# A change to a kernel

A Trainium2 kernel in raw Bass. Each change is traced through the code before it is run; then its result is given, and at the end why.

## The inputs

From the reference program:

~~~python
kernel_name = 'mk_conv_seq_d4_conv_nchw512_r2_6983b7'
~~~

The reference program's inputs, by name, type and shape:

~~~text
x: float32 [8, 256, 32, 32]
L0_conv_w_proj: float32 [256, 768]
L0_conv_b_proj: float32 [768]
L0_conv_w_out: float32 [256, 256]
L0_conv_b_out: float32 [256]
L1_conv_gn_w: float32 [256]
L1_conv_gn_b: float32 [256]
L1_conv_wq: float32 [256, 256]
L1_conv_bq: float32 [256]
L1_conv_wk: float32 [256, 256]
L1_conv_bk: float32 [256]
L1_conv_wv: float32 [256, 256]
L1_conv_bv: float32 [256]
L1_conv_wo: float32 [256, 256]
L1_conv_bo: float32 [256]
L2_conv_f_w: float32 [256, 256]
L2_conv_f_b: float32 [256]
L2_conv_g_w: float32 [256, 256]
L2_conv_g_b: float32 [256]
L2_conv_h_w: float32 [256, 256]
L2_conv_h_b: float32 [256]
L2_conv_o_w: float32 [256, 256]
L2_conv_o_b: float32 [256]
L3_conv_w_qk: float32 [256, 256]
L3_conv_b_qk: float32 [256]
L3_conv_w_v: float32 [256, 256]
L3_conv_b_v: float32 [256]
L3_conv_mix_weight: float32 [2, 32]
L3_conv_w_out: float32 [256, 256]
L3_conv_bn_weight: float32 [256]
L3_conv_bn_bias: float32 [256]
~~~

## The kernel

This version passes the check below. Parts that the changes do not touch are left out, as marked.

~~~python
from contextlib import ExitStack
import concourse.bass as bass
from concourse import mybir
F32 = mybir.dt.float32
F32R = mybir.dt.float32r
ALU = mybir.AluOpType
ACT = mybir.ActivationFunctionType
X = mybir.AxisListType.X
P = 128
B = 8
C = 256
N = 1024
CT = C // P
NT = N // P
HALF = N // 2
HEADS = 8
D = C // HEADS
G = P // D
NG = HEADS // G
# ... lines 20 to 45 stand in the diff
        s += [("s", layer, it) for it in range(NT)]
        s += [("v", layer, 0), ("v", layer, 1), ("m", layer)]
        for n in range(NT):
            s += [("st", layer, n)]
            s += [("pv", layer, n - 1)] if n else []
            s += [("den", layer, 0)] if n == NT // 2 else []
        s += [("pv", layer, NT - 1), ("den", layer, 1)]
# ... lines 53 to 65 stand in the diff
        s += [("qk_hi", layer, t, ct) for t in range(2) for ct in range(CT)]
        s += [("v_hi", layer, 0), ("v_hi", layer, 1)]
        for n in range(NT):
            s += [("exp_hi", layer, n), ("exp", layer, n)]
            s += [("pv_out", layer, 0)] if n == NT // 2 else []
        s += [("pv_out", layer, 1)]
    s += [("x3_hi", 0), ("x3_hi", 1), ("kt_exp", 0), ("kt_exp", 1), ("mix_exp",), ("g_hi", 0), ("g_hi", 1),
# ... lines 73 to 91 stand in the diff
        s += [("gn", k) for k in range(4)] if layer == 1 else []
        s += [("var", layer), ("newton", layer, 0), ("newton", layer, 1), ("newton", layer, 2)]
        s += [("scale", layer), ("offset", layer), ("shift", layer)] if layer == 1 else [("shift", layer)]
        for ct in range(CT):
# ... lines 96 to 109 left out
    s += [("mix", k) for k in range(4)] + [("mix_sum",), ("mix_rec",), ("mix_pi",)]
    s += [("g_lo", 0), ("g_lo", 1), ("smt_lo", 0), ("smt_lo", 1)]
# ... lines 112 to 118 stand in the diff
    def __init__(self, names):
        assert len(set(names)) == len(names)
        self.names, self.count, self.place = names, len(names), {n: k + 1 for k, n in enumerate(names)}
    def at(self, b, *name):
        return (b + 1) * self.count + self.place[name]
# ... lines 124 to 127 left out
    def one(self, *name):
        assert self.todo.pop(0) == name, name
        return 1
def last_reader(name):
    kind, rest = name[0], name[1:]
# ... lines 133 to 139 stand in the diff
        "kt": ("vector", "kt_in", *rest), "qv": ("vector", "qv_in"), "mt": ("vector", "kbar"),
        "g": ("vector", "g_lo", CT - 1), "smt": ("vector", "smt_lo", *rest), "z": ("scalar", "z_kept", *rest),
    }[kind]
def conv_seq_kernel(nc, x, L0_w_proj, L0_b_proj, L0_w_out, L0_b_out, L1_gn_w, L1_gn_b, L1_wq, L1_bq,
                    L1_wk, L1_bk, L1_wv, L1_bv, L1_wo, L1_bo, L2_f_w, L2_f_b, L2_g_w, L2_g_b, L2_h_w,
# ... lines 145 to 151 stand in the diff
    def leaver(b, *name):
        k = place[name]
        former = tiles[k - SLOTS] if k >= SLOTS else [n for n in tiles if slot(*n) == k][-1]
# ... lines 155 to 163 left out
    with ExitStack() as ctx:
        def sb(name, shape, dt=F32):
            return ctx.enter_context(nc.sbuf_tensor(name, shape, dt))
        def sem(name):
            return ctx.enter_context(nc.semaphore(name))
        def share(*uses):
            made = {}
            for use in uses[:-1]:
                with ExitStack() as short:
                    for name, shape, dt in use:
                        made[name] = short.enter_context(nc.sbuf_tensor(name, shape, dt))
            for name, shape, dt in uses[-1]:
                made[name] = sb(name, shape, dt)
            return made
        w0h = sb("w0h", [P, CT, 3, C], F32R)
        w0l = sb("w0l", [P, CT, 3, C], F32R)
        wo0h = sb("wo0h", [P, CT, C], F32R)
        wo0l = sb("wo0l", [P, CT, C], F32R)
# ... lines 182 to 184 left out
        ident = sb("ident", [P, P])
        ones = sb("ones", [P, P])
        ones_r = sb("ones_r", [P, P], F32R)
        gn_avg = sb("gn_avg", [P, P])
        heads_mask = sb("heads_mask", [P, P])
        mix_own = sb("mix_own", [P, P])
# ... lines 191 to 196 stand in the diff
        small = sb("small", [P, 128])
# ... lines 198 to 209 stand in the diff
        stage, p0, qk_r = shared["stage"], shared["p0"], shared["qk_r"]
        shared = share([("vh", [P, NT, C], F32R), ("vl", [P, NT, C], F32R), ("ph", [P, 2, N], F32R),
                        ("pl", [P, 2, N], F32R), ("p12", [P, 2, N], F32), ("tmp", [P, N], F32),
# ... lines 213 to 222 left out
        zin, xin3, fin, stack = (shared[n] for n in ("zin", "xin3", "fin", "stack"))
        tile = [ctx.enter_context(nc.psum_tensor(f"tile{k}", [P, N], F32)) for k in range(SLOTS)]
        pv = ctx.enter_context(nc.psum_tensor("pv", [P, N], F32))
        names = ["bq0", "bk0", "bv0", "bo0", "gnw", "gnb", "bq1", "bk1", "bv1", "bo1", "bq2", "bk2",
                 "bv2", "bo2", "b3", "bnw", "bnb", "bvo1", "bvo2", "scale", "shift", "bnscale", "bnshift"]
        def col(name, ct=None):
            k = 2 * names.index(name)
            return cols[:, k:k + 2] if ct is None else cols[:, k + ct:k + ct + 1]
# ... lines 231 to 242 left out
        weights_in = sem("weights_in"); vectors_in = sem("vectors_in"); consts_made = sem("consts_made")
        setup_tensor = sem("setup_tensor"); setup_scalar = sem("setup_scalar"); setup_vector = sem("setup_vector")
        tensor_done = sem("tensor_done"); scalar_done = sem("scalar_done")
# ... lines 246 to 256 stand in the diff
        block = ctx.enter_context(nc.Block())
        @block.sync
        def _(sp):
# ... lines 260 to 265 left out
            sp.dma_start(x_in[:], x_v[0]).then_inc(x_loaded, 16)
# ... lines 267 to 270 left out
            for name, v in (("bo0", L0_b_out), ("gnw", L1_gn_w), ("gnb", L1_gn_b), ("bq1", L1_bq),
                            ("bk1", L1_bk), ("bv1", L1_bv), ("bo1", L1_bo), ("bq2", L2_f_b), ("bk2", L2_g_b),
                            ("bv2", L2_h_b), ("bo2", L2_o_b), ("b3", L3_b_qk), ("bnw", L3_bn_w), ("bnb", L3_bn_b)):
                sp.dma_start(col(name), v.rearrange("(t p) -> p t", p=P)).then_inc(vectors_in, 16)
            for h in range(G):
                sp.dma_start(mixcol[D * h:D * h + D, :], L3_mix.rearrange("m d -> d m")).then_inc(vectors_in, 16)
            for k, v in enumerate((L3_b_qk, L3_b_v)):
                sp.dma_start(b3row[:, k * C:(k + 1) * C],
                             v.rearrange("(a n) -> a n", a=1).broadcast_to((P, C))).then_inc(vectors_in, 16)
            sp.wait_ge(setup_scalar, 19)
            sp.dma_start(w3f_dram, w3f[:]).then_inc(w3_kept, 16)
            sp.dma_start(wo3_dram, wo3[:]).then_inc(w3_kept, 16)
            sp.wait_ge(w3_kept, 32)
# ... lines 284 to 298 stand in the diff
                sp.dma_start(wo3[:], wo3_dram).then_inc(w3_back, 16)
                if not last:
                    sp.dma_start(x_in[:], x_v[b + 1]).then_inc(x_loaded, 16)
                sp.wait_ge(vector_done, vector.at(b, "x", 2, 1, 1))
                sp.dma_start(x3_dram[b], act[:]).then_inc(x3_stored, 16)
                sp.wait_ge(scalar_done, scalar.at(b, "z_kept", CT - 1))
                sp.dma_start(z_dram[b], zbuf[:]).then_inc(z_stored, 16)
# ... lines 306 to 308 left out
            sp.wait_ge(x3_stored, 16 * B)
# ... lines 310 to 325 left out
        def _(pool):
            pe = nc.gpsimd
            made = 0
            def note(ins):
                nonlocal made
                made += 1
                ins.then_inc(consts_made, 1)
                pool.wait_ge(consts_made, made)
# ... lines 334 to 344 left out
            for m, w in ((gn_avg, 8), (heads_mask, D)):
                v = m[:].rearrange("p (a w) -> p a w", w=w)
                note(pe.affine_select(out=v, in_=v, compare_op=ALU.is_ge, fill=0.0, base=0,
# ... lines 348 to 364 stand in the diff
                a5 = act[:].rearrange("p t (y c s) -> p t y c s", y=2 * POOLED, s=2)
                r5 = row_sum[:].rearrange("p t (y s) c -> p t y s c", s=2)
                x4 = xp[:].rearrange("p t (y c) -> p t y c", y=POOLED)
                pool.wait_ge(vector_done, vector.at(b, "x", 2, 1, 1))
                for k in range(5):
                    if k:
                        pool.wait_ge(pool_done, gps.at(b, "pool", k - 1, CT - 1))
# ... lines 372 to 382 left out
        def _(act_e):
            sc = nc.scalar
            ID = ACT.Identity
            def tile_wait(b, *name):
                act_e.wait_ge(tensor_done, tensor.at(b, *name))
                return tile[slot(*name)][:]
            act_e.wait_ge(weights_in, 16 * 13)
            w0 = stage[:, 0:3 * U].rearrange("p (t h s d) -> p t s h d", t=CT, h=HEADS, s=3)
            for ct in range(CT):
                for s in range(3):
# ... lines 393 to 399 stand in the diff
            for k, dst in enumerate((flat(wqk[1, "q", "h"]), flat(wqk[1, "k", "h"]), acc0[:, 0, 0:U],
                                     flat(wqk[2, "q", "h"]), flat(wqk[2, "k", "h"]), acc0[:, 1, 0:U],
                                     flat(w3h), None, flat(wo3))):
                act_e.wait_ge(setup_tensor, k + 1)
                src = tile[k % SLOTS][:, 0:U]
                src3 = src.rearrange("p (t n) -> p t n", t=CT)
                if k == 7:
                    sc.activation(w3f[:, :, C:], src3, ID).then_inc(setup_scalar, 1)
                else:
                    sc.activation(dst, src, ID).then_inc(setup_scalar, 1)
                if k == 6:
                    sc.activation(w3f[:, :, 0:C], src3, ID).then_inc(setup_scalar, 1)
            for k in range(2):
                act_e.wait_ge(setup_tensor, 10 + k)
                sc.activation(flat(wqk[1 + k, "v", "h"]), tile[k][:, 0:U], ID).then_inc(setup_scalar, 1)
            sc.activation(pairs[:, 46:47], ones[:, 0:1], ID).then_inc(scalar_done, scalar.count)
            with act_e.Fori(0, B) as b:
                scalar.start()
                act_e.wait_ge(x_loaded, 16 * b + 16)
                act_e.wait_ge(z_stored, 16 * b)
                act_e.wait_ge(x3_stored, 16 * b)
                act_e.wait_ge(pool_done, gps.before(b, "pool", 4, CT - 1))
                act_e.wait_ge(tensor_done, tensor.before(b, "z", CT - 1))
                for ct in range(CT):
                    sc.activation(xh[:, ct, :], x_in[:, ct, :], ID).then_inc(scalar_done, scalar.one("x_hi", ct))
# ... lines 425 to 472 stand in the diff
                        act_e.wait_ge(vector_done, vector.at(b, "x", 1, 1, 1))
                        for ct in range(CT):
                            sc.activation(side[:, 0, ct, :], act[:, ct, :], ID
                                          ).then_inc(scalar_done, scalar.one("feat_hi", ct))
                    act_e.wait_ge(vector_done, vector.at(b, "var", layer))
                    sc.activation(vln, veps, ACT.Ln).then_inc(scalar_done, scalar.one("ln", layer))
                    act_e.wait_ge(scalar_done, scalar.at(b, "ln", layer))
                    sc.activation(y0, vln, ACT.Exp, scale=-0.5).then_inc(scalar_done, scalar.one("inv_std", layer))
                    act_e.wait_ge(vector_done, vector.at(b, "shift", layer))
# ... lines 482 to 484 left out
                    for t in range(2):
                        for ct in range(CT):
                            sc.activation(qk_r[:, t, 0, ct, :], tile_wait(b, "qk", layer, t, ct), ID,
                                          bias=col(f"b{'qk'[t]}{layer}", ct)
# ... lines 489 to 493 left out
                        act_e.wait_ge(tensor_done, tensor.at(b, "pv", layer, 4 * half + 3))
# ... lines 495 to 500 left out
                            act_e.wait_ge(tensor_done, tensor.at(b, "pv", layer, n - 2))
# ... lines 502 to 543 left out
        def _(dve):
            ve = nc.vector
            TT, STT, TS = ve.tensor_tensor, ve.scalar_tensor_tensor, ve.tensor_scalar
# ... lines 547 to 555 left out
            for k, hi, lo in ((0, wqk[1, "q", "h"], wqk[1, "q", "l"]), (1, wqk[1, "k", "h"], wqk[1, "k", "l"]),
# ... lines 557 to 559 left out
                TT(flat(lo), tile[k % SLOTS][:, 0:U], f(flat(hi)), ALU.subtract).then_inc(setup_vector, 1)
            for k in range(2):
                dve.wait_ge(setup_scalar, 20 + k)
                TT(flat(wqk[1 + k, "v", "l"]), tile[k][:, 0:U], f(flat(wqk[1 + k, "v", "h"])), ALU.subtract
                   ).then_inc(setup_vector, 1)
            dve.wait_ge(setup_tensor, 12)
            dve.wait_ge(vectors_in, 16 * NVEC)
            for k in range(2):
                TT(col(f"bvo{k + 1}"), pv[:, 2 * k:2 * k + 2], col(f"bo{k + 1}"), ALU.add).then_inc(setup_vector, 1)
            for m in range(2):
# ... lines 570 to 575 stand in the diff
                vector.start()
                def own(*step):
                    dve.wait_ge(vector_done, vector.at(b, *step))
                def tile_wait(*name):
                    dve.wait_ge(tensor_done, tensor.at(b, *name))
                    return tile[slot(*name)]
                def scalar_wait(*step):
                    dve.wait_ge(scalar_done, scalar.at(b, *step))
                dve.wait_ge(tensor_done, tensor.before(b, "z", CT - 1))
                for ct in range(CT):
                    scalar_wait("x_hi", ct)
                    TT(xl[:, ct, :], x_in[:, ct, :], f(xh[:, ct, :]), ALU.subtract
                       ).then_inc(vector_done, vector.one("x_lo", ct))
                def qk0_lo(t, g):
                    scalar_wait("qk0_hi", t, g)
                    STT(qk_r[:, t, 1, g, :], tile[slot("qk0", t, g)][:], col(("bq0", "bk0")[t], g),
                        f(qk_r[:, t, 0, g, :]), ALU.add, ALU.subtract).then_inc(vector_done, vector.one("qk0_lo", t, g))
                def max0(g, h, it):
                    t = tile_wait("s0", g, h, it)
                    ve.tensor_reduce(maxima[:, h * NT + it:h * NT + it + 1], t[:], X, ALU.max
                                     ).then_inc(vector_done, vector.one("max0", g, h, it))
                def negate(key, heads, last):
# ... lines 598 to 600 left out
                    TS(hi, m3, -1.0, None, ALU.mult).then_inc(vector_done, vector.one("neg_hi", *key))
                    own("neg_hi", *key)
                    ve.tensor_copy(negmax[:, 0:heads, 0, :], f(hi)).then_inc(vector_done, vector.one("neg_copy", *key))
                    STT(negmax[:, 0:heads, 1, :], m3, -1.0, f(hi), ALU.mult, ALU.subtract
                        ).then_inc(vector_done, vector.one("neg_lo", *key))
                def spread(dst, src):
                    return TT(dst.rearrange("p (t n) -> p t n", t=NT),
                              src.rearrange("p (a n) -> p a n", a=1).broadcast_to((NMAX, NT, P)),
                              mask8[:].rearrange("p (t a) -> p t a", a=1).broadcast_to((NMAX, NT, P)), ALU.mult)
                def add0(g, jt, h):
                    scalar_wait("exp0", g, jt, h)
# ... lines 612 to 637 stand in the diff
                    for h in range(G):
# ... lines 639 to 661 stand in the diff
                            ve.bn_stats(stats[:, ct, k, :], act[:, ct, k * HALF:(k + 1) * HALF]
                                        ).then_inc(vector_done, vector.one("stat", layer, 2 * ct + k))
                    own("stat", layer, 3)
                    ve.memset(pairs[:, 45:46], 0.0)
# ... lines 666 to 672 stand in the diff
                            TT(side[:, 1, ct, :], act[:, ct, :], f(side[:, 0, ct, :]), ALU.subtract
                               ).then_inc(vector_done, vector.one("feat_lo", ct))
                    statistics(layer)
                    own("mv", layer, 1)
                    if layer == 1:
                        t = tile_wait("gn", 0)
                        ve.tensor_copy(gmean, t[:, 0:2]).then_inc(vector_done, vector.one("gn", 0))
                        own("gn", 0)
                        TT(gdev, mv[:, :, 0], gmean, ALU.subtract).then_inc(vector_done, vector.one("gn", 1))
# ... lines 682 to 738 left out
                    def reciprocal(half):
                        den = tile_wait("den", layer, half)
                        ve.reciprocal(den[:, 0:HALF], den[:, 0:HALF]).then_inc(vector_done, vector.one("rec", layer, half))
# ... lines 742 to 745 left out
                        TT(r3, r3, tile[slot("den", layer, half)][:, 0:HALF].rearrange("p (a n) -> p a n", a=1).broadcast_to((P, CT, HALF)),
                           ALU.mult).then_inc(vector_done, vector.one("out", layer, half))
# ... lines 748 to 764 left out
                                dve.wait_ge(tensor_done, tensor.at(b, "den", layer, 0))
# ... lines 766 to 856 left out
            for b in range(B):
                for ct in range(CT):
# ... lines 859 to 861 left out
                    TT(fin[:, b % 2, ct, :], zin[:, b % 2, ct, :], xin3[:, b % 2, ct, :], ALU.add).then_inc(bn_added, 1)
        @block.tensor
        def _(pe):
            mm = nc.tensor.matmul
            halves = [slice(0, HALF), slice(HALF, N)]
            def three(out, lhs, rhs, first=True, last=True):
                n, parts = len(lhs[0]), ((0, 0), (0, 1), (1, 0))
                for kt_ in range(n):
                    for m, (a, c) in enumerate(parts):
                        ins = mm(out, lhs[a][kt_], rhs[c][kt_], start=first and kt_ == 0 and m == 0,
# ... lines 872 to 878 stand in the diff
                    pe.wait_ge(setup_vector, (8, 9, 9, 10, 11, 11)[k - SLOTS])
                w = stage[:, (4 + k) * U:(5 + k) * U].rearrange("p (t n) -> p t n", t=CT)
# ... lines 881 to 886 left out
            pe.wait_ge(setup_vector, 12)
# ... lines 888 to 906 left out
            with pe.Fori(0, B) as b:
                tensor.start()
                def scalar_wait(*step):
                    pe.wait_ge(scalar_done, scalar.at(b, *step))
                def vector_wait(*step):
                    pe.wait_ge(vector_done, vector.at(b, *step))
                def free(*name):
                    engine, count = leaver(b, *name)
                    pe.wait_ge(scalar_done if engine == "scalar" else vector_done, count)
                    return tile[slot(*name)]
                kts = range(CT)
                def qk0(t, g):
                    o = free("qk0", t, g)
                    for s in halves:
                        ins = three(o[:, s], [[w[:, kt_, t, g * P:(g + 1) * P] for kt_ in kts] for w in (w0h, w0l)],
# ... lines 922 to 929 stand in the diff
                                 start=True, stop=True)
                    ins.then_inc(tensor_done, tensor.one("s0", g, h, it))
                def m0(g):
                    vector_wait("neg_lo", g)
                    o = free("m0", g)
                    for h in range(G):
                        ins = nc.tensor.transpose(o[0:NMAX, h * P:(h + 1) * P],
                                                  negmax[:, h].rearrange("p s t -> p (s t)"), ident[:])
                    ins.then_inc(tensor_done, tensor.one("m0", g))
# ... lines 939 to 944 stand in the diff
                                 start=True, stop=True)
                    ins.then_inc(tensor_done, tensor.one("st0", g, jt, h))
                def pv0(g, jt):
                    scalar_wait("exp0", g, jt, G - 1)
                    if jt == 0 and g == 1:
                        scalar_wait("pv0_out", 0)
                    for s in halves:
                        for h in range(G):
                            ins = mm(pv[D * h:D * h + D, s], v0[:, jt, g * P + D * h:g * P + D * h + D],
# ... lines 954 to 971 stand in the diff
                        ins = three(o[:, q * C:(q + 1) * C], [[v[:, kt_, i] for kt_ in kts] for v in (xh, xl)],
                                    [[w[:, kt_, 2, :] for kt_ in kts] for w in (w0h, w0l)])
# ... lines 974 to 1010 stand in the diff
                        mm(free("gn", 0)[:, 0:2], gn_avg[:], mv[:, :, 0], start=True, stop=True
                           ).then_inc(tensor_done, tensor.one("gn", 0))
                        vector_wait("gn", 3)
# ... lines 1014 to 1016 left out
                    vector_wait("norm_lo", layer, 1)
# ... lines 1018 to 1073 left out
                        ins.then_inc(tensor_done, tensor.one("pv", layer, n))
# ... lines 1075 to 1079 left out
                        ins.then_inc(tensor_done, tensor.one("den", layer, half))
# ... lines 1081 to 1158 left out
~~~

## The check

Each version is built for the chip and then run in the instruction-level simulator with its race detector on. The run must end, and the outputs must be finite and agree with the reference within bounds. A version can fail by a data race, a semaphore race, a deadlock, NaN or inf, wrong values, a read of memory that it has not written, or a refusal by the build. The simulator fills memory that was never written with NaN and refuses most reads of bytes that still belong to an earlier tile.

## Change 1, to the kernel above

~~~diff
--- before.py
+++ after.py
@@ -20,26 +20,32 @@
 IMAX = 96
 NMAX = 2 * NT
 K0 = IMAX + NMAX
+SEG = D // NT
 SLOTS = 3
 WIN = 16
 POOLED = 16
 N2 = POOLED * POOLED
+def adder(g, jt, h):
+    if jt in (0, NT - 1):
+        return None
+    on_pool = 2 + (jt % 2 == 0) if g == 0 else 1 + (jt % 2 == 0)
+    return "pool" if h < on_pool else "vector"
 def tensor_steps():
-    s = [("qk0", 0, 0), ("qk0", 1, 0), ("v0", 0), ("v0", 1)]
+    s = [("qk0", t, g) for g in range(NG) for t in range(2)]
     for h in range(G):
-        s += [("s0", 0, h, it) for it in range(NT)]
-        s += [("qk0", h, 1)] if h < 2 else []
+        s += [("s0", 0, h, it) for it in range(NT // 2)] + ([("v0", h - 1)] if h in (1, 2) else [])
+        s += [("s0", 0, h, it) for it in range(NT // 2, NT)]
     s += [("m0", 0)]
     for jt in range(NT):
-        s += [("st0", 0, jt, h) for h in range(G)]
-        s += [("pv0", 0, jt - 1)] if jt else []
-        s += [("s0", 1, *divmod(G * jt + k, NT)) for k in range(G)]
-    s += [("pv0", 0, NT - 1), ("m0", 1)]
+        for k in range(G):
+            s += [("st0", 0, jt, k), ("s0", 1, *divmod(G * jt + k, NT))]
+            s += [("pv0", 0, jt - 1)] if jt and k == 1 else []
+    s += [("m0", 1), ("pv0", 0, NT - 1), ("den0", 0)]
     for jt in range(NT):
         s += [("st0", 1, jt, h) for h in range(G)]
         s += [("pv0", 1, jt - 1)] if jt else []
-        s += [("den0", 0)] if jt == 1 else []
-    s += [("pv0", 1, NT - 1), ("den0", 1), ("out0", 0), ("out0", 1)]
+        s += [("ex0", 0), ("ex0+", 0)] if jt == 2 else []
+    s += [("den0", 1), ("pv0", 1, NT - 1), ("ex0", 1), ("ex0+", 1), ("out0", 0), ("out0", 1)]
     for layer in (1, 2):
         s += [("gn", 0), ("gn", 1)] if layer == 1 else []
         s += [("qk", layer, t, ct) for t in range(2) for ct in range(CT)]
@@ -53,13 +59,13 @@
     s += [("kt", 0), ("kt", 1), ("qv",), ("mt",), ("g",), ("smt", 0), ("smt", 1), ("z", 0), ("z", 1)]
     return s
 def scalar_steps():
-    s = [("x_hi", 0), ("x_hi", 1), ("qk0_hi", 0, 0), ("qk0_hi", 1, 0), ("v0_kept", 0), ("v0_kept", 1),
-         ("qk0_hi", 0, 1), ("qk0_hi", 1, 1)]
-    s += [("exp0", 0, jt, h) for jt in range(NT) for h in range(G)] + [("pv0_out", 0)]
+    s = [("x_hi", 0), ("x_hi", 1)] + [("qk0_hi", t, g) for g in range(NG) for t in range(2)]
+    s += [("v0_kept", 0), ("v0_kept", 1)]
+    s += [("exp0", 0, jt, h) for jt in range(NT) for h in range(G)] + [("pv0_out",)]
     for jt in range(NT):
-        s += [("res_hi", 0)] if jt == 5 else []
+        s += [("res_hi", 0, 0), ("res_hi", 0, 1)] if jt == 5 else []
         s += [("exp0", 1, jt, h) for h in range(G)]
-    s += [("pv0_out", 1), ("res_hi", 1)]
+    s += [("res_hi", 1, 0), ("res_hi", 1, 1)]
     for layer in (1, 2):
         s += [("feat_hi", 0), ("feat_hi", 1)] if layer == 2 else []
         s += [("ln", layer), ("inv_std", layer), ("norm_hi", layer, 0), ("norm_hi", layer, 1)]
@@ -73,19 +79,25 @@
           ("smt_hi", 0), ("smt_hi", 1), ("z_kept", 0), ("z_kept", 1)]
     return s
 def vector_steps():
-    s = [("x_lo", 0), ("x_lo", 1), ("qk0_lo", 0, 0), ("qk0_lo", 1, 0)]
-    for h in range(G):
-        s += [("max0", 0, h, it) for it in range(NT)]
-        s += [("qk0_lo", h, 1)] if h < 2 else []
+    s = [("x_lo", 0), ("x_lo", 1)] + [("qk0_lo", t, g) for g in range(NG) for t in range(2)]
+    s += [("max0", 0, h, it) for h in range(G) for it in range(NT)]
     for g in range(NG):
         s += [("neg_hi", g), ("neg_copy", g), ("neg_lo", g)] + [("max_rows", g, h) for h in range(G)]
         for jt in range(NT):
+            mine = [("add0", g, jt, h) for h in range(G) if adder(g, jt, h) == "vector"]
             if g == 0:
-                s += [("max0", 1, *divmod(G * jt + k, NT)) for k in range(G)]
+                for k in range(G):
+                    s += [("max0", 1, *divmod(G * jt + k, NT))]
+                    s += mine[k // 2:k // 2 + 1] if k % 2 else []
             else:
-                s += [("rec0", 0), ("res", 0)] if jt == 2 else [("res_lo", 0)] if jt == 6 else []
-            s += [("add0", g, jt, 2), ("add0", g, jt, 3)] if jt else []
-    s += [("rec0", 1), ("res", 1), ("res_lo", 1), ("x1", 0), ("x1", 1)]
+                s += mine
+            if g == 1:
+                s += [("rec0", 0), ("rows0", 0, 0), ("rows0", 0, 1)] if jt == 1 else []
+                s += [("res", 0, 0), ("res", 0, 1)] if jt == 3 else []
+                s += [("res_lo", 0, 0), ("res_lo", 0, 1)] if jt == 5 else []
+    s += [("rec0", 1), ("rows0", 1, 0), ("rows0", 1, 1), ("res", 1, 0), ("res", 1, 1)]
+    s += [("res_lo", 1, 0), ("res_lo", 1, 1)]
+    s += [("x1", k, ct) for k in range(2) for ct in range(CT)]
     for layer in (1, 2):
         s += [("feat_lo", 0), ("feat_lo", 1)] if layer == 2 else []
         s += [("stat", layer, k) for k in range(4)] + [("mv", layer, 0), ("mv", layer, 1)]
@@ -112,7 +124,7 @@
     s += [("z_stat", ct, k) for ct in range(CT) for k in range(2)]
     return s
 def pool_steps():
-    s = [("add0", g, jt, h) for g in range(NG) for jt in range(1, NT) for h in range(2)]
+    s = [("add0", g, jt, h) for g in range(NG) for jt in range(1, NT) for h in range(G) if adder(g, jt, h) == "pool"]
     s += [("pool", k, ct) for k in range(5) for ct in range(CT)]
     return s
 class Steps:
@@ -133,7 +145,8 @@
     return {
         "qk0": ("vector", "qk0_lo", *rest), "v0": ("scalar", "v0_kept", *rest),
         "s0": ("vector", "max0", *rest), "m0": ("vector", "max_rows", *rest, G - 1),
-        "st0": ("scalar", "exp0", *rest), "den0": ("vector", "res", *rest), "out0": ("vector", "x1", *rest),
+        "st0": ("scalar", "exp0", *rest), "den0": ("vector", "rec0", *rest),
+        "ex0": ("vector", "res", *rest, 1), "out0": ("vector", "x1", *rest, CT - 1),
         "gn": ("vector", "gn", 0) if rest == (0,) else ("vector", "var", 1),
         "qk": ("vector", "qk_lo", *rest), "s": ("vector", "max", *rest), "v": ("vector", "v_lo", *rest),
         "m": ("vector", "max_in", *rest), "st": ("scalar", "exp", *rest), "den": ("vector", "out", *rest),
@@ -145,7 +158,7 @@
                     L2_h_b, L2_o_w, L2_o_b, L3_w_qk, L3_b_qk, L3_w_v, L3_b_v, L3_mix, L3_w_out,
                     L3_bn_w, L3_bn_b, out):
     tensor, scalar, vector, gps = (Steps(f()) for f in (tensor_steps, scalar_steps, vector_steps, pool_steps))
-    tiles = [n for n in tensor.names if not n[0].startswith("pv")]
+    tiles = [n for n in tensor.names if not n[0].startswith("pv") and not n[0].endswith("+")]
     place = {n: k for k, n in enumerate(tiles)}
     def slot(*name):
         return place[name] % SLOTS
@@ -191,6 +204,8 @@
         mix_other = sb("mix_other", [P, P])
         mixcol = sb("mixcol", [P, 2])
         mask8 = sb("mask8", [NMAX, NT])
+        segment = sb("segment", [P, 2 * D - SEG])
+        seg_own = sb("seg_own", [P, NT])
         cols = sb("cols", [P, 48])
         b3row = sb("b3row", [P, 2 * C])
         pool_w = sb("pool_w", [P, POOLED, POOLED])
@@ -198,12 +213,15 @@
         max_in = sb("max_in", [P, N], F32R)
         bn_rows = sb("bn_rows", [P, CT, 2 * B, 6])
         raw = sb("raw", [P, N])
+        rec0 = sb("rec0", [P, P])
         act = sb("act", [P, CT, N])
         shared = share([("x_in", [P, CT, N], F32)], [("v0", [P, NT, C], F32)])
         x_in, v0 = shared["x_in"], shared["v0"]
         shared = share([("xh", [P, CT, N], F32R), ("xl", [P, CT, N], F32R)], [("acc0", [P, G, N], F32)])
         xh, xl, acc0 = shared["xh"], shared["xl"], shared["acc0"]
-        side = sb("side", [P, 2, CT, N], F32R)
+        shared = share([("side_front", [P, 3 * N], F32), ("rows0", [P, NT, P], F32)],
+                       [("side", [P, 2, CT, N], F32R)])
+        side, rows0 = shared["side"], shared["rows0"]
         shared = share([("stage", [P, 32 * C], F32)],
                        [("p0", [P, 2, G, N], F32)],
                        [("qk_r", [P, 2, 2, CT, N], F32R)])
@@ -246,11 +264,11 @@
         vector_done = sem("vector_done"); pool_done = sem("pool_done")
         w3_kept = sem("w3_kept"); w3_back = sem("w3_back")
         x_loaded = sem("x_loaded"); act_loaded = sem("act_loaded")
-        stacked = [sem(f"stacked{g}") for g in range(NG)]
+        stacked = [[sem(f"stacked{g}{h}") for h in range(G)] for g in range(NG)]
+        key_ones_in = sem("key_ones_in")
         x3_stored = sem("x3_stored"); z_stored = sem("z_stored")
         bn_in = [sem("bn_in0"), sem("bn_in1")]; bn_steps = sem("bn_steps"); bn_scaled = sem("bn_scaled")
         bn_added = sem("bn_added"); stored = [sem("stored0"), sem("stored1")]
-        STACK_DMAS = 2 * G * 3 + 1
         NVEC = 3 * G + 14 + G + 2
         U = CT * C
         ctx.enter_context(nc.allow_non_contiguous_dma(reason="vectors of a few hundred elements"))
@@ -284,15 +302,15 @@
             def batch(b, last):
                 for g in range(NG):
                     sp.wait_ge(vector_done, vector.at(b, "qk0_lo", 1, g))
-                    for t, parts in enumerate(((0, 0, 1), (0, 1, 0))):
-                        for h in range(G):
-                            for k, part in enumerate(parts):
-                                sp.dma_start(stack[D * k:D * k + D, t, g, h, :].bitcast(F32),
-                                             qk_r[D * h:D * h + D, t, part, g, :].bitcast(F32)
-                                             ).then_inc(stacked[g], 16)
-                    sp.dma_start(stack[IMAX:K0, 1, g].rearrange("p h (a n) -> p (h a) n", n=P).bitcast(F32),
-                                 ones[0:NMAX, :].rearrange("p (a n) -> p a n", a=1)
-                                 .broadcast_to((NMAX, G * N // P, P))).then_inc(stacked[g], 16)
+                    parts = qk_r[:].rearrange("p t s c n -> p (t s) c n")
+                    for h in range(G):
+                        for k, pair in enumerate((slice(0, 4, 2), slice(0, 4, 3), slice(1, 3))):
+                            sp.dma_start(stack[D * k:D * k + D, :, g, h, :].bitcast(F32),
+                                         parts[D * h:D * h + D, pair, g, :].bitcast(F32)
+                                         ).then_inc(stacked[g][h], 16)
+                sp.dma_start(stack[IMAX:K0, 1].rearrange("p g h (a n) -> p (g h a) n", n=P).bitcast(F32),
+                             ones[0:NMAX, :].rearrange("p (a n) -> p a n", a=1)
+                             .broadcast_to((NMAX, NG * G * N // P, P))).then_inc(key_ones_in, 16)
                 sp.dma_start(act[:], x_v[b]).then_inc(act_loaded, 16)
                 sp.wait_ge(tensor_done, tensor.at(b, "pv0", 1, NT - 1))
                 sp.dma_start(w3f[:], w3f_dram).then_inc(w3_back, 16)
@@ -348,17 +366,24 @@
                                       pattern=[[-w, P // w], [0, w]], channel_multiplier=1))
                 note(pe.affine_select(out=v, in_=v, compare_op=ALU.is_ge, fill=0.0, base=w - 1,
                                       pattern=[[w, P // w], [0, w]], channel_multiplier=-1))
+            note(pe.memset(segment[:], 0.0))
+            note(pe.memset(segment[:, D - SEG:D], 1.0))
             pe.memset(win_r[:, 0:1], 1.0).then_inc(pool_done, gps.count)
             with pool.Fori(0, B) as b:
                 gps.start()
                 for g in range(NG):
-                    for jt in range(1, NT):
-                        for h in range(2):
+                    for jt in range(1, NT - 1):
+                        for h in range(G):
+                            if adder(g, jt, h) != "pool":
+                                continue
                             pool.wait_ge(scalar_done, scalar.at(b, "exp0", g, jt, h))
                             if g == 1 and jt == 1:
                                 pool.wait_ge(tensor_done, tensor.at(b, "den0", 0))
                             if jt > 1:
-                                pool.wait_ge(pool_done, gps.at(b, "add0", g, jt - 1, h))
+                                if adder(g, jt - 1, h) == "pool":
+                                    pool.wait_ge(pool_done, gps.at(b, "add0", g, jt - 1, h))
+                                else:
+                                    pool.wait_ge(vector_done, vector.at(b, "add0", g, jt - 1, h))
                             first = p0[:, 0, h, :] if jt == 1 else acc0[:, h, :]
                             pe.tensor_tensor(acc0[:, h, :], first, p0[:, jt % 2, h, :], ALU.add
                                              ).then_inc(pool_done, gps.one("add0", g, jt, h))
@@ -393,7 +418,7 @@
                     sc.activation(w0h[:, ct, s, :].rearrange("p (h d) -> p h d", h=HEADS), w0[:, ct, s], ID
                                   ).then_inc(setup_scalar, 1)
             sc.activation(wo0h[:].rearrange("p t n -> p (t n)"), stage[:, 3 * U:4 * U], ID).then_inc(setup_scalar, 1)
-            act_e.wait_ge(consts_made, 14)
+            act_e.wait_ge(consts_made, 16)
             sc.activation(ones_r[:], ones[:], ID).then_inc(setup_scalar, 1)
             sc.activation(max_in[:], raw[:], ID).then_inc(setup_scalar, 1)
             flat = lambda w: w[:].rearrange("p t n -> p (t n)")
@@ -425,48 +450,47 @@
                 def qk0_hi(t, g):
                     sc.activation(qk_r[:, t, 0, g, :], tile_wait(b, "qk0", t, g), ID, bias=col(("bq0", "bk0")[t], g)
                                   ).then_inc(scalar_done, scalar.one("qk0_hi", t, g))
-                qk0_hi(0, 0)
-                qk0_hi(1, 0)
+                for g in range(NG):
+                    for t in range(2):
+                        qk0_hi(t, g)
                 act_e.wait_ge(vector_done, vector.at(b, "x_lo", 1))
                 for k in range(2):
                     sc.activation(v0[:, 4 * k:4 * k + 4, :].rearrange("p t n -> p (t n)"), tile_wait(b, "v0", k), ID
                                   ).then_inc(scalar_done, scalar.one("v0_kept", k))
-                qk0_hi(0, 1)
-                qk0_hi(1, 1)
+                def summed(g, jt, h):
+                    if jt == NT - 1:
+                        act_e.wait_ge(tensor_done, tensor.at(b, "den0", g))
+                    elif adder(g, max(jt, 1), h) == "pool":
+                        act_e.wait_ge(pool_done, gps.at(b, "add0", g, max(jt, 1), h))
+                    else:
+                        act_e.wait_ge(vector_done, vector.at(b, "add0", g, max(jt, 1), h))
                 def exp0(g, jt, h):
                     if jt >= 2:
                         act_e.wait_ge(tensor_done, tensor.at(b, "pv0", g, jt - 2))
-                        summed = max(jt - 2, 1)
+                        summed(g, jt - 2, h)
                     elif g == 1:
                         act_e.wait_ge(tensor_done, tensor.at(b, "pv0", 0, NT - 2 + jt))
-                        summed = NT - 2 + jt
-                    if jt >= 2 or g == 1:
-                        of = g if jt >= 2 else 0
-                        if h < 2:
-                            act_e.wait_ge(pool_done, gps.at(b, "add0", of, summed, h))
-                        else:
-                            act_e.wait_ge(vector_done, vector.at(b, "add0", of, summed, h))
+                        summed(0, NT - 2 + jt, h)
                     sc.activation(p0[:, jt % 2, h, :], tile_wait(b, "st0", g, jt, h), ACT.Exp, scale=float(D) ** -0.5
                                   ).then_inc(scalar_done, scalar.one("exp0", g, jt, h))
-                def pv0_out(g):
-                    act_e.wait_ge(tensor_done, tensor.at(b, "pv0", g, NT - 1))
-                    if g == 1:
-                        act_e.wait_ge(vector_done, vector.at(b, "res_lo", 0))
-                    sc.activation(raw[:], pv[:], ID).then_inc(scalar_done, scalar.one("pv0_out", g))
                 def res_hi(g):
-                    act_e.wait_ge(vector_done, vector.at(b, "res", g))
-                    sc.activation(side[:, 0, g, :], raw[:], ID, bias=col("bv0", g)
-                                  ).then_inc(scalar_done, scalar.one("res_hi", g))
+                    for k in range(2):
+                        act_e.wait_ge(vector_done, vector.at(b, "res", g, k))
+                        s = slice(k * HALF, (k + 1) * HALF)
+                        sc.activation(side[:, 0, g, s], raw[:, s], ID, bias=col("bv0", g)
+                                      ).then_inc(scalar_done, scalar.one("res_hi", g, k))
                 for g in range(NG):
                     if g == 0:
-                        for s in stacked:
-                            act_e.wait_ge(s, 16 * STACK_DMAS * b + 16 * STACK_DMAS)
+                        for s in stacked[0] + stacked[1]:
+                            act_e.wait_ge(s, 48 * b + 48)
                     for jt in range(NT):
                         if g == 1 and jt == 5:
                             res_hi(0)
                         for h in range(G):
                             exp0(g, jt, h)
-                    pv0_out(g)
+                    if g == 0:
+                        act_e.wait_ge(tensor_done, tensor.at(b, "pv0", 0, NT - 1))
+                        sc.activation(raw[:], pv[:], ID).then_inc(scalar_done, scalar.one("pv0_out"))
                 res_hi(1)
                 for layer in (1, 2):
                     if layer == 2:
@@ -570,6 +594,14 @@
                 for dst, src in ((mix_own, m), (mix_other, 1 - m)):
                     v = lambda w: w[:].rearrange("p (h m e) -> p m h e", h=G, m=2)[:, m]
                     TS(v(dst), v(heads_mask), mixcol[:, src:src + 1], None, ALU.mult).then_inc(setup_vector, 1)
+            for q in range(NT):
+                TT(seg_own[:, q:q + 1], ident[:, SEG * q:SEG * q + 1], ident[:, D + SEG * q:D + SEG * q + 1], ALU.add
+                   ).then_inc(setup_vector, 1)
+            dve.wait_ge(setup_vector, 27)
+            for k in (2, 3):
+                src = ident[:, k * D:(k + 1) * D].rearrange("p (t e) -> p t e", e=SEG)[:, :, 0]
+                TT(seg_own[:], seg_own[:], src, ALU.add).then_inc(setup_vector, 1)
+                dve.wait_ge(setup_vector, 26 + k)
             TT(mask8[:], ident[0:NMAX, 0:NT], ident[0:NMAX, NT:NMAX], ALU.add).then_inc(setup_vector, 1)
             ve.memset(pairs[:, 47:48], 1.0).then_inc(vector_done, vector.count)
             with dve.Fori(0, B) as b:
@@ -612,26 +644,43 @@
                     if g == 1 and jt == 1:
                         dve.wait_ge(tensor_done, tensor.at(b, "den0", 0))
                     if jt > 1:
-                        own("add0", g, jt - 1, h)
+                        if adder(g, jt - 1, h) == "vector":
+                            own("add0", g, jt - 1, h)
+                        else:
+                            dve.wait_ge(pool_done, gps.at(b, "add0", g, jt - 1, h))
                     first = p0[:, 0, h, :] if jt == 1 else acc0[:, h, :]
                     TT(acc0[:, h, :], first, p0[:, jt % 2, h, :], ALU.add).then_inc(vector_done, vector.one("add0", g, jt, h))
+                def inverse0(g):
+                    den = tile_wait("den0", g)
+                    ve.reciprocal(rec0[:], den[:, 0:P]).then_inc(vector_done, vector.one("rec0", g))
+                    own("rec0", g)
+                    for k in range(2):
+                        t = slice(k * NT // 2, (k + 1) * NT // 2)
+                        TT(rows0[:, t, :], rec0[:].rearrange("p (a n) -> p a n", a=1).broadcast_to((P, NT // 2, P)),
+                           seg_own[:, t].rearrange("p (t a) -> p t a", a=1).broadcast_to((P, NT // 2, P)), ALU.mult
+                           ).then_inc(vector_done, vector.one("rows0", g, k))
                 def normalise0(g):
-                    den = tile_wait("den0", g)
-                    ve.reciprocal(den[:], den[:]).then_inc(vector_done, vector.one("rec0", g))
-                    own("rec0", g)
-                    scalar_wait("pv0_out", g)
-                    TT(raw[:], raw[:], den[:], ALU.mult).then_inc(vector_done, vector.one("res", g))
+                    if g == 0:
+                        scalar_wait("pv0_out")
+                    else:
+                        dve.wait_ge(tensor_done, tensor.at(b, "pv0", 1, NT - 1))
+                    for k, name in enumerate(("ex0", "ex0+")):
+                        dve.wait_ge(tensor_done, tensor.at(b, name, g))
+                        s = slice(k * HALF, (k + 1) * HALF)
+                        TT(raw[:, s], (raw if g == 0 else pv)[:, s], tile[slot("ex0", g)][:, s], ALU.mult
+                           ).then_inc(vector_done, vector.one("res", g, k))
                 def res_lo(g):
-                    scalar_wait("res_hi", g)
-                    STT(side[:, 1, g, :], raw[:], col("bv0", g), f(side[:, 0, g, :]), ALU.add, ALU.subtract
-                        ).then_inc(vector_done, vector.one("res_lo", g))
-                qk0_lo(0, 0)
-                qk0_lo(1, 0)
+                    for k in range(2):
+                        scalar_wait("res_hi", g, k)
+                        s = slice(k * HALF, (k + 1) * HALF)
+                        STT(side[:, 1, g, s], raw[:, s], col("bv0", g), f(side[:, 0, g, s]), ALU.add, ALU.subtract
+                            ).then_inc(vector_done, vector.one("res_lo", g, k))
+                for g in range(NG):
+                    for t in range(2):
+                        qk0_lo(t, g)
                 for h in range(G):
                     for it in range(NT):
                         max0(0, h, it)
-                    if h < 2:
-                        qk0_lo(h, 1)
                 for g in range(NG):
                     negate((g,), G, ("max0", g, G - 1, NT - 1))
                     t = tile_wait("m0", g)
@@ -639,23 +688,31 @@
                         spread(stack[IMAX:K0, 0, g, h, :], t[0:NMAX, h * P:(h + 1) * P]
                                ).then_inc(vector_done, vector.one("max_rows", g, h))
                     for jt in range(NT):
+                        mine = [h for h in range(G) if adder(g, jt, h) == "vector"]
                         if g == 0:
                             for k in range(G):
                                 max0(1, *divmod(G * jt + k, NT))
-                        elif jt == 2:
-                            normalise0(0)
-                        elif jt == 6:
-                            res_lo(0)
-                        if jt:
-                            add0(g, jt, 2)
-                            add0(g, jt, 3)
+                                for h in mine[k // 2:k // 2 + 1] if k % 2 else []:
+                                    add0(g, jt, h)
+                        else:
+                            for h in mine:
+                                add0(g, jt, h)
+                            if jt == 1:
+                                inverse0(0)
+                            elif jt == 3:
+                                normalise0(0)
+                            elif jt == 5:
+                                res_lo(0)
+                inverse0(1)
                 normalise0(1)
                 res_lo(1)
                 dve.wait_ge(act_loaded, 16 * b + 16)
-                for ct in range(CT):
-                    t = tile_wait("out0", ct)
-                    STT(act[:, ct, :], t[:], col("bo0", ct), act[:, ct, :], ALU.add, ALU.add
-                        ).then_inc(vector_done, vector.one("x1", ct))
+                for k in range(2):
+                    t = tile_wait("out0", k)
+                    for ct in range(CT):
+                        a = act[:, ct, k * HALF:(k + 1) * HALF]
+                        STT(a, t[:, ct * HALF:(ct + 1) * HALF], col("bo0", ct), a, ALU.add, ALU.add
+                            ).then_inc(vector_done, vector.one("x1", k, ct))
                 def statistics(layer):
                     for ct in range(CT):
                         for k in range(2):
@@ -666,7 +723,7 @@
                     for ct in range(CT):
                         ve.bn_aggr(mv[:, ct, :], stats[:, ct]).then_inc(vector_done, vector.one("mv", layer, ct))
                 for layer in (1, 2):
-                    own(*(("x1", 1) if layer == 1 else ("x", 1, 1, 1)))
+                    own(*(("x1", 1, 1) if layer == 1 else ("x", 1, 1, 1)))
                     if layer == 2:
                         for ct in range(CT):
                             scalar_wait("feat_hi", ct)
@@ -872,7 +929,7 @@
                                  stop=last and kt_ == n - 1 and m == 2)
                 return ins
             pe.wait_ge(weights_in, 16 * 13)
-            pe.wait_ge(consts_made, 14)
+            pe.wait_ge(consts_made, 16)
             for k in range(9):
                 if k >= SLOTS:
                     pe.wait_ge(setup_scalar, 10 + k - SLOTS)
@@ -922,8 +979,8 @@
                                     [[v[:, kt_, s] for kt_ in kts] for v in (xh, xl)])
                     ins.then_inc(tensor_done, tensor.one("qk0", t, g))
                 def s0(g, h, it):
-                    if h == 0 and it == 0:
-                        pe.wait_ge(stacked[g], 16 * STACK_DMAS * b + 16 * STACK_DMAS)
+                    if it == 0:
+                        pe.wait_ge(stacked[g][h], 48 * b + 48)
                     o = free("s0", g, h, it)
                     for s in halves:
                         ins = mm(o[:, s], stack[0:IMAX, 0, g, h, it * P:(it + 1) * P], stack[0:IMAX, 1, g, h, s],
@@ -939,6 +996,8 @@
                 def st0(g, jt, h):
                     if jt == 0:
                         vector_wait("max_rows", g, h)
+                        if g == 0 and h == 0:
+                            pe.wait_ge(key_ones_in, 16 * b + 16)
                     o = free("st0", g, jt, h)
                     for s in halves:
                         ins = mm(o[:, s], stack[0:K0, 1, g, h, jt * P:(jt + 1) * P], stack[0:K0, 0, g, h, s],
@@ -954,18 +1013,33 @@
                                      p0[:, jt % 2, h, s], start=jt == 0, stop=jt == NT - 1)
                     ins.then_inc(tensor_done, tensor.one("pv0", g, jt))
                 def den0(g):
-                    pe.wait_ge(pool_done, gps.at(b, "add0", g, NT - 1, 1))
-                    vector_wait("add0", g, NT - 1, G - 1)
+                    for h in range(G):
+                        if adder(g, NT - 2, h) == "pool":
+                            pe.wait_ge(pool_done, gps.at(b, "add0", g, NT - 2, h))
+                        else:
+                            vector_wait("add0", g, NT - 2, h)
+                    scalar_wait("exp0", g, NT - 1, G - 1)
                     o = free("den0", g)
-                    for s in halves:
-                        for h in range(G):
-                            ins = mm(o[D * h:D * h + D, s], ones[:, 0:D], acc0[:, h, s], start=True, stop=True)
+                    for q in range(NT):
+                        seg = segment[:, D - SEG - SEG * q:2 * D - SEG - SEG * q]
+                        i = slice(q * P, (q + 1) * P)
+                        for k, src in enumerate((acc0, p0[:, (NT - 1) % 2])):
+                            for h in range(G):
+                                ins = mm(o[D * h:D * h + D, 0:P], seg, src[:, h, i],
+                                         start=q == 0 and k == 0, stop=q == NT - 1 and k == 1)
                     ins.then_inc(tensor_done, tensor.one("den0", g))
+                def ex0(g):
+                    o = free("ex0", g)
+                    for k, name in enumerate(("ex0", "ex0+")):
+                        vector_wait("rows0", g, k)
+                        mm(o[:, halves[k]], heads_mask[:], rows0[:, k * NT // 2:(k + 1) * NT // 2, :],
+                           start=True, stop=True).then_inc(tensor_done, tensor.one(name, g))
                 scalar_wait("x_hi", CT - 1)
                 vector_wait("x_lo", CT - 1)
-                qk0(0, 0)
-                qk0(1, 0)
-                for k in range(2):
+                for g in range(NG):
+                    for t in range(2):
+                        qk0(t, g)
+                def v0_tile(k):
                     o = free("v0", k)
                     for q in range(4):
                         i = slice((4 * k + q) * P, (4 * k + q + 1) * P)
@@ -974,37 +1048,37 @@
                     ins.then_inc(tensor_done, tensor.one("v0", k))
                 for h in range(G):
                     for it in range(NT):
+                        if it == NT // 2 and h in (1, 2):
+                            v0_tile(h - 1)
                         s0(0, h, it)
-                    if h < 2:
-                        qk0(h, 1)
                 m0(0)
                 for jt in range(NT):
-                    for h in range(G):
-                        st0(0, jt, h)
-                    if jt:
-                        pv0(0, jt - 1)
                     for k in range(G):
+                        st0(0, jt, k)
                         s0(1, *divmod(G * jt + k, NT))
+                        if jt and k == 1:
+                            pv0(0, jt - 1)
+                m0(1)
                 pv0(0, NT - 1)
-                m0(1)
+                den0(0)
                 for jt in range(NT):
                     for h in range(G):
                         st0(1, jt, h)
                     if jt:
                         pv0(1, jt - 1)
-                    if jt == 1:
-                        den0(0)
+                    if jt == 2:
+                        ex0(0)
+                den0(1)
                 pv0(1, NT - 1)
-                den0(1)
-                for g in range(NG):
-                    scalar_wait("res_hi", g)
-                    vector_wait("res_lo", g)
-                for ct in range(CT):
-                    o = free("out0", ct)
-                    for s in halves:
-                        ins = three(o[:, s], [[w[:, kt_, ct * P:(ct + 1) * P] for kt_ in kts] for w in (wo0h, wo0l)],
-                                    [[side[:, part, kt_, s] for kt_ in kts] for part in range(2)])
-                    ins.then_inc(tensor_done, tensor.one("out0", ct))
+                ex0(1)
+                for k in range(2):
+                    scalar_wait("res_hi", 1, k)
+                    vector_wait("res_lo", 1, k)
+                    o = free("out0", k)
+                    for ct in range(CT):
+                        ins = three(o[:, halves[ct]], [[w[:, kt_, ct * P:(ct + 1) * P] for kt_ in kts] for w in (wo0h, wo0l)],
+                                    [[side[:, part, kt_, halves[k]] for kt_ in kts] for part in range(2)])
+                    ins.then_inc(tensor_done, tensor.one("out0", k))
                 for layer in (1, 2):
                     if layer == 1:
                         vector_wait("mv", 1, 1)
~~~

### Trace

1. Hunks in order.
- Steps: `SEG = 32 // 8 = 4`; `adder` splits the `add0` work; the tensor, scalar, vector and pool lists are reordered; `den0(0)` now stands before the `st0(1, ...)` block; `ex0`/`ex0+` are new.
- `last_reader`: `den0` is released by `rec0`, `ex0` by `res`, `out0` by `x1`. `tiles` drops names ending in `+`.
- SBUF: `segment`, `seg_own`, `rec0`; `rows0` shares memory with `side`.
- Semaphores: `stacked[g][h]`, `key_ones_in`; `STACK_DMAS` goes.
- sync: paired stack DMAs, one DMA of ones. gpsimd: two memsets, split adds.
- scalar: `consts_made` 16, `summed`, split `res_hi`; only one `pv0_out` remains.
- vector: `seg_own` setup, `inverse0`, `normalise0`, halves.
- tensor: `den0` over `segment`, `ex0`, interleaved `st0`/`s0`/`v0`, `out0` by halves.

2. Stack DMAs. `qk_r` viewed as `p (t s) c n` has index 2t+s. `slice(0, 4, 2)` gives 0,2 (parts 0,0); `slice(0, 4, 3)` gives 0,3 (parts 0,1); `slice(1, 3)` gives 1,2 (parts 1,0). The removed tables `(0, 0, 1)` and `(0, 1, 0)` say the same. Three DMAs per (g,h) make 48, matching `48 * b + 48`. Both sides have shape [32, 2, 1024].

3. Do the exps overwrite `qk_r` (shared with `p0`) too early? Scalar waits for all eight entries of `stacked[0] + stacked[1]` first. The ones DMA does not read `qk_r`, and `st0(0,0,0)` waits `key_ones_in` at 16b+16. Closed.

4. Constants. Two more `note` calls raise 14 to 16, and both waits were raised. On vector, the setup increments before the loop over `q` are left out in part; the wait for 27 fits 19 plus 8, with 19 taken from unseen lines. The following waits 28 and 29 follow from two more adds.

5. `den0` arithmetic. `segment` has 60 columns with ones at 28..31. For q=0 the slice is 28:60, ones in its columns 0..3; for q=3 it is 16:48, ones in 12..15; for q=7 it is 0:32, ones in 28..31. Partition 32h+4q+r of columns 0:128 thus gets the sum for query block q. `start` is set once per head, and each head writes its own 32-partition quadrant, which is the zero region's partition extent in the Trainium skill's PSUM page. The sum takes `acc0` (jt 0..6) and `p0[:, 1]` (jt 7). Complete.

6. `rows0` bytes. `side_front` takes 3N floats, so `rows0` lies on `side[:, 1, 1, :]`. `res_lo(1)` writes there, after `normalise0(1)` has waited for both `ex0` and `ex0+`. `inverse0(1)` rewrites it only after `normalise0(0)` waited for `ex0+` of group 0. Ordered.

7. Does g=0 stall under the new interleaving? For even jt, e.g. jt=2, `mine` = [3], issued after k=1. It needs `exp0(0,2,3)`, hence `st0(0,2,3)`. Number the tiles of that jt: st k=0 is 0, s0 is 1, st k=1 is 2, s0 is 3, st k=2 is 4, s0 is 5, st k=3 is 6. Tile 6 needs tile 3 freed by `max0` for k=1, which vector issues before that add. Tile 5 needs tile 2 freed by `exp0(0,2,1)`. It moves. For jt=1, `mine` = [2, 3], after k=1 and k=3; tile 4 needs tile 1, freed at k=0. It moves too. At jt=7 `mine` is empty.

8. Now the hand-over to g=1. Number all entries of `tiles`: qk0 0..3; 32 `s0` and 2 `v0` 4..37; `m0(0)` 38; 64 of `st0`/`s0` 39..102; `m0(1)` 103; `pv0` is excluded; `den0(0)` 104; `st0(1,0,0)` 105, `st0(1,0,1)` 106, `st0(1,0,2)` 107. With `SLOTS = 3`, 107 and 104 share slot 2, and `former = tiles[k - SLOTS]` is `den0(0)`.

9. Who releases it? `"den0": ("vector", "rec0", *rest)`, so `free("st0", 1, 0, 2)` makes the tensor engine wait for vector's `rec0(0)`. The tail of `leaver` is left out; it is read as returning that engine's count, as its use in `free` shows.

10. Where does vector issue `rec0(0)`? In the g=1 loop: jt=0 has empty `mine` since `adder` gives None. At jt=1:
`for h in mine: add0(g, jt, h)` comes first, then `if jt == 1: inverse0(0)`.
`adder(1, 1, h)`: `on_pool = 1 + 0 = 1`, so `mine` = [1, 2, 3]. The step list agrees: `s += mine`, then `("rec0", 0)`, so the assertion in `one` raises nothing.

11. What does `add0(1,1,1)` need? Its first line is `scalar_wait("exp0", g, jt, h)`, that is `exp0(1,1,1)`. Scalar issues it only after `tile_wait(b, "st0", 1, 1, 1)`. Tensor issues `st0(1,1,1)` after `st0(1,0,2)`, since its loop is jt outer, h inner.

12. Can anything break the loop? Tensor stands at `st0(1,0,2)` for `rec0(0)`; vector stands at `add0(1,1,1)` for `exp0(1,1,1)`; scalar stands at `exp0(1,0,2)` for the tile of `st0(1,0,2)`. Each queue is held by its own front wait, and no other engine counts `vector_done` upward inside the batch. Before the change `den0(0)` stood after `st0(1,1,*)` and `normalise0(0)` preceded the adds of jt=2, so that circle was absent. It closes in batch 0 on every schedule.

13. Remaining places. `exp0` at jt≥2 waits for `add0(g, max(jt-2,1), h)`, covering both `p0` halves; g=1 jt=1 waits for `den0(0)`. `acc0` over `xh`/`xl` is written only after `exp0(0,1,h)`, which follows both `v0` tiles on tensor. `out0` last reader `x1(k, 1)` is the second read of the tile. None of these precedes the stall with an error.

14. Weighing. The arithmetic, the aliasing and the DMA counts hold on the printed lines. The slot circle tensor → `rec0(0)` → `add0(1,1,1)` → `exp0(1,1,1)` → `st0(1,1,1)` behind `st0(1,0,2)` is certain, in the first batch. The forecast is that the run stops in a deadlock.

Verdict before the run: it deadlocks (chance of passing: 3 in 100).

### Result

The version was refused by the build.

~~~text
AssertionError: tensor_tensor: in0 and in1 cannot both be in PSUM; an instruction reads at most one non-scalar input from PSUM (copy one to SBUF first)
  line 1230, in kernel: conv_seq_kernel(nc, *args)
  line 567, in conv_seq_kernel: @block.vector
  line 707, in _: normalise0(1)
  line 670, in normalise0: TT(raw[:, s], (raw if g == 0 else pv)[:, s], tile[slot("ex0", g)][:, s], ALU.mult
~~~

## Trying a fix

`normalise0(1)` gives `TT` two PSUM tensors, `pv` and `tile[slot("ex0", 1)]`; the build allows one. The change set this off by dropping scalar's copy of `pv` for group 1. Restoring that copy into `raw`, after `res_lo(0)` has read it, supplies an SBUF input. It also restores the name ("pv0_out", 0), which the unchanged wait in tensor's `pv0` looks up; the list now holds only ("pv0_out",).

The refusal hides the circle of steps 8 to 12. A second one follows: `ex0(0)` is tile 117, so `st0(1,3,2)`, tile 120, waits for `res(0,1)`. Vector issues that after `add0(1,3,2)`, which needs `exp0(1,3,2)`. Both circles need `inverse0(0)` and `normalise0(0)` before the adds of their `jt`; moving the branches ahead keeps the new tensor order.

~~~diff
--- before.py
+++ after.py
@@ -62,9 +62,9 @@
     s = [("x_hi", 0), ("x_hi", 1)] + [("qk0_hi", t, g) for g in range(NG) for t in range(2)]
     s += [("v0_kept", 0), ("v0_kept", 1)]
-    s += [("exp0", 0, jt, h) for jt in range(NT) for h in range(G)] + [("pv0_out",)]
+    s += [("exp0", 0, jt, h) for jt in range(NT) for h in range(G)] + [("pv0_out", 0)]
     for jt in range(NT):
         s += [("res_hi", 0, 0), ("res_hi", 0, 1)] if jt == 5 else []
         s += [("exp0", 1, jt, h) for h in range(G)]
-    s += [("res_hi", 1, 0), ("res_hi", 1, 1)]
+    s += [("pv0_out", 1), ("res_hi", 1, 0), ("res_hi", 1, 1)]
     for layer in (1, 2):
         s += [("feat_hi", 0), ("feat_hi", 1)] if layer == 2 else []
@@ -91,9 +91,8 @@
                     s += mine[k // 2:k // 2 + 1] if k % 2 else []
             else:
-                s += mine
-            if g == 1:
                 s += [("rec0", 0), ("rows0", 0, 0), ("rows0", 0, 1)] if jt == 1 else []
                 s += [("res", 0, 0), ("res", 0, 1)] if jt == 3 else []
                 s += [("res_lo", 0, 0), ("res_lo", 0, 1)] if jt == 5 else []
+                s += mine
     s += [("rec0", 1), ("rows0", 1, 0), ("rows0", 1, 1), ("res", 1, 0), ("res", 1, 1)]
     s += [("res_lo", 1, 0), ("res_lo", 1, 1)]
@@ -489,7 +488,8 @@
                         for h in range(G):
                             exp0(g, jt, h)
-                    if g == 0:
-                        act_e.wait_ge(tensor_done, tensor.at(b, "pv0", 0, NT - 1))
-                        sc.activation(raw[:], pv[:], ID).then_inc(scalar_done, scalar.one("pv0_out"))
+                    act_e.wait_ge(tensor_done, tensor.at(b, "pv0", g, NT - 1))
+                    if g == 1:
+                        act_e.wait_ge(vector_done, vector.at(b, "res_lo", 0, 1))
+                    sc.activation(raw[:], pv[:], ID).then_inc(scalar_done, scalar.one("pv0_out", g))
                 res_hi(1)
                 for layer in (1, 2):
@@ -661,12 +661,9 @@
                            ).then_inc(vector_done, vector.one("rows0", g, k))
                 def normalise0(g):
-                    if g == 0:
-                        scalar_wait("pv0_out")
-                    else:
-                        dve.wait_ge(tensor_done, tensor.at(b, "pv0", 1, NT - 1))
+                    scalar_wait("pv0_out", g)
                     for k, name in enumerate(("ex0", "ex0+")):
                         dve.wait_ge(tensor_done, tensor.at(b, name, g))
                         s = slice(k * HALF, (k + 1) * HALF)
-                        TT(raw[:, s], (raw if g == 0 else pv)[:, s], tile[slot("ex0", g)][:, s], ALU.mult
+                        TT(raw[:, s], raw[:, s], tile[slot("ex0", g)][:, s], ALU.mult
                            ).then_inc(vector_done, vector.one("res", g, k))
                 def res_lo(g):
@@ -696,6 +693,4 @@
                                     add0(g, jt, h)
                         else:
-                            for h in mine:
-                                add0(g, jt, h)
                             if jt == 1:
                                 inverse0(0)
@@ -704,4 +699,6 @@
                             elif jt == 5:
                                 res_lo(0)
+                            for h in mine:
+                                add0(g, jt, h)
                 inverse0(1)
                 normalise0(1)
~~~

Each `res` multiply now reads `raw` from SBUF and only `ex0` from PSUM. Both `pv0_out` names exist, and each step list follows its code order. `rec0(0)` needs only `den0(0)`, and `res(0,1)` needs tiles sent before the blocked `st0`, so both circles open. No tensor or byte count grows. What remains is risk in parts never yet built or run: the `ex0` operand shapes, the left-out waits and the memory shared by `rows0` and `side`. Passing is more likely than not. Chance of passing: 77 in 100.

The patched version failed with a data race.

~~~text
RaceCondition: Single-core race (core 0)
READ(seg_own) without proper synchronization with prior op WRITE(seg_own) which is DVE instruction #28, but this READ is only synchronized with DVE instructions through #27.
Prior Instruction I-1500 : DVE TensorTensor out=[dt.float32@seg_own_set+7:[[8, 128], [1, 1]]] in=[dt.float32@ident_set+28:[[128, 128], [1, 1]], dt.float32@ident_set+60:[[128, 128], [1, 1]]] op=AluOpType.add  update:S[setup_vector]++1
Current Instruction I-1502 : DVE TensorTensor wait:S[setup_vector]>=27 out=[dt.float32@seg_own_set:[[8, 128], [1, 8]]] in=[dt.float32@seg_own_set:[[8, 128], [1, 8]], dt.float32@ident_set+64:[[128, 128], [4, 8]]] op=AluOpType.add  update:S[setup_vector]++1
~~~

### A second try, on top of the first

The first try's fault is gone: the version builds, and a fault that the refusal hid shows in setup, before the batch loop, so the reordering is still untested. The change's sum over `seg_own[:]` waits for `setup_vector` 27, yet the column add for q=7, which writes `seg_own_set+7`, is DVE instruction #28. Recounted: `w0l` and `wo0l` likely take 7, the `lo` parts of the tile loop reach the 12 that tensor waits for, the two `v` parts make 14, `bvo` 16, the mixing masks 20, and eight columns 28. Step 4 took 19 for the 20. The waits after the two sums have the same slip: `26 + k` gives 28 and 29 where their own increments are the 29th and 30th. All three need one more.

~~~diff
--- before.py
+++ after.py
@@ -598,9 +598,9 @@
                 TT(seg_own[:, q:q + 1], ident[:, SEG * q:SEG * q + 1], ident[:, D + SEG * q:D + SEG * q + 1], ALU.add
                    ).then_inc(setup_vector, 1)
-            dve.wait_ge(setup_vector, 27)
+            dve.wait_ge(setup_vector, 28)
             for k in (2, 3):
                 src = ident[:, k * D:(k + 1) * D].rearrange("p (t e) -> p t e", e=SEG)[:, :, 0]
                 TT(seg_own[:], seg_own[:], src, ALU.add).then_inc(setup_vector, 1)
-                dve.wait_ge(setup_vector, 26 + k)
+                dve.wait_ge(setup_vector, 27 + k)
             TT(mask8[:], ident[0:NMAX, 0:NT], ident[0:NMAX, NT:NMAX], ALU.add).then_inc(setup_vector, 1)
             ve.memset(pairs[:, 47:48], 1.0).then_inc(vector_done, vector.count)
~~~

Waiting for 28 covers the write of q=7, 29 covers the first sum before the second reads it, and 30 covers the second before the loop reads `seg_own`. Each count is already reached by increments issued earlier on vector, so no wait can hang. The batch loop has not been run in this form; a race or another circle of waits there is the main risk, and the printed orders speak against both. Chance of passing: 80 in 100.

The patched version passed the check.

The pass confirms the three higher waits on `setup_vector`, and with them the first try's batch loop as a whole; the patched version was not run on a chip. The patch cures the race: each sum now waits for its producer. The split of the first 20 increments rests partly on left-out lines, while the message bears out the total of 28. The message names only the wait for 27; the raises to 29 and 30 rest on the same count, and no run tested them apart. The two patches give up reading `pv` directly for group 1. No run tested the reordering or the restored name alone.

## Why change 1 failed

The Trainium skill's PSUM page gives the rule that decides the refusal: a VectorE instruction may take at most one tensor input from PSUM. Before the change, `pv0_out(g)` put an SBUF copy in front of the multiply for both groups.

The second fault has its own rule. The Trainium skill's VectorE page says that the pipeline drain does not make a read after a write on the same engine safe. A `setup_vector` wait must therefore count the last write that the next sum reads.

On a chip. The build refuses this version, so no program exists and nothing reaches a chip.

The trace in hindsight. No step checked the memory of the operands in `normalise0`. Step 6 used that function only for its waits on `ex0` and `ex0+`, and step 13 listed the remaining places without it. The printed declarations of `pv` and `tile` showed the fault.

The deadlock of steps 8 to 12 recounts correctly from the printed lines, with the tail of `leaver` read as step 9 reads it. It was never run, since the refusal came first, and the patched version no longer has that order. Step 14 ranked it first although a refusal while building comes earlier. The trace also stopped short of the second circle, through `ex0(0)`, which the first try recounts and which was not run either.

Step 1 saw that only one `pv0_out` remains, but did not compare the new name with the unchanged `scalar_wait("pv0_out", 0)` in tensor's `pv0`. By the printed `at`, `self.place[name]` has no such key, so building the tensor block would have stopped there too. The patched version has the key.

Step 4 fitted the wait of 27 to 19 earlier increments in unseen lines instead of counting them. The race in the run of the first try shows that the number was one short, and it came up in setup, before the batch loop. The waits 28 and 29 that the same step accepted after the two sums are one short as well.

To carry over. When a change lets a VectorE instruction with two tensor inputs read PSUM directly, check where the other tensor input lives for every value of the loop or group index, since at most one may be in PSUM. Do this before tracing schedules, because the builder rejects it first. Count the increments in front of a new semaphore wait; do not infer them from the number that the wait holds.
